# Finer pipelining of the feed-forward block: first activation-code block split by feature halves, last up-projection maximum taken earlier, and one chunk of the up product moved between engines

A Trainium2 kernel in raw Bass, reviewed for correctness before it was run.

## The reference

~~~python
import numpy as np
import jax
import jax.numpy as jnp
def _softmax(x, axis=-1):
    return jax.nn.softmax(x, axis=axis)
def _gelu(x):
    return jax.nn.gelu(x, approximate=True)
def _silu(x):
    return jax.nn.silu(x)
def _sigmoid(x):
    return jax.nn.sigmoid(x)
def _layernorm(x, axis=-1, eps=1e-05):
    m = jnp.mean(x, axis=axis, keepdims=True)
    v = jnp.var(x, axis=axis, keepdims=True)
    return (x - m) / jnp.sqrt(v + eps)
def _scatter_add(tgt, idx, src, axis=0):
    return tgt.at[idx].add(src)
def _segment_sum(src, seg, n):
    return jax.ops.segment_sum(src, seg, n)
kernel_name = 'mk_gps_d1_gnn_r8_1ba78e'
def setup_inputs(seed: int=0):
    np.random.seed(seed)
    _w = jnp.asarray
    def _rec_inputs():
        import jax
        import jax.numpy as jnp
        _gk = jax.random.key(seed)
        x = -0.0002117 + 1 * jax.random.normal(jax.random.fold_in(_gk, 1), (1250, 1024), jnp.float32)
        src = jax.random.randint(jax.random.fold_in(_gk, 2), (20000,), 0, 1250, jnp.int32)
        dst = jnp.minimum((1250 * jax.random.uniform(jax.random.fold_in(_gk, 3), (20000,)) ** 2.0).astype(jnp.int32), 9999)
        _o = jnp.argsort(dst, stable=True)
        src = src[_o]
        dst = dst[_o]
        return (x, src, dst)
    x, src, dst = _rec_inputs()
    def _L0_gnn_setup():
        import jax, jax.numpy as jnp
        import numpy as np
        N_NODES = 3125
        N_EDGES = 50000
        D = 1024
        def _sage_layer(h, edge_src, edge_dst, deg_inv, W_self, W_neigh, b):
            msg = h[edge_src]
            agg = jax.ops.segment_sum(msg, edge_dst, num_segments=h.shape[0])
            mean = agg * deg_inv[:, None]
            return h @ W_self + mean @ W_neigh + b
        key = jax.random.key(seed)
        ks = jax.random.split(key, 8)
        s = 1.0 / np.sqrt(D)
        return {'x': jax.random.normal(ks[0], (N_NODES, D), dtype=jnp.float32), 'edge_src': jax.random.randint(ks[1], (N_EDGES,), 0, N_NODES, dtype=jnp.int32), 'edge_dst': jax.random.randint(ks[2], (N_EDGES,), 0, N_NODES, dtype=jnp.int32), 'W_self0': jax.random.normal(ks[3], (D, D), dtype=jnp.float32) * s, 'W_neigh0': jax.random.normal(ks[4], (D, D), dtype=jnp.float32) * s, 'b0': jnp.zeros((D,), dtype=jnp.float32), 'W_self1': jax.random.normal(ks[5], (D, D), dtype=jnp.float32) * s, 'W_neigh1': jax.random.normal(ks[6], (D, D), dtype=jnp.float32) * s, 'b1': jnp.zeros((D,), dtype=jnp.float32)}
    _L0_gnn_all = _L0_gnn_setup()
    _L0_gnn_in = {k: v for k, v in _L0_gnn_all.items() if k in ('W_self0', 'W_neigh0', 'b0', 'W_self1', 'W_neigh1', 'b1')}
    del _L0_gnn_all
    def _L0_mix_setup():
        import jax, jax.numpy as jnp
        import numpy as np
        D_IN = 1024
        D_ATT = 1024
        D_OUT = 1024
        N, S = (8, 512)
        key = jax.random.key(seed)
        ks = jax.random.split(key, 5)
        sc_in = 1.0 / np.sqrt(D_IN)
        sc_att = 1.0 / np.sqrt(D_ATT)
        return {'x': jax.random.normal(ks[0], (N, S, D_IN), dtype=jnp.float32), 'Wq': jax.random.normal(ks[1], (D_IN, D_ATT), dtype=jnp.float32) * sc_in, 'bq': jnp.zeros((D_ATT,), dtype=jnp.float32), 'Wk': jax.random.normal(ks[2], (D_IN, D_ATT), dtype=jnp.float32) * sc_in, 'bk': jnp.zeros((D_ATT,), dtype=jnp.float32), 'Wv': jax.random.normal(ks[3], (D_IN, D_ATT), dtype=jnp.float32) * sc_in, 'bv': jnp.zeros((D_ATT,), dtype=jnp.float32), 'Wo': jax.random.normal(ks[4], (D_ATT, D_OUT), dtype=jnp.float32) * sc_att, 'bo': jnp.zeros((D_OUT,), dtype=jnp.float32)}
    _L0_mix_all = _L0_mix_setup()
    _L0_mix_in = {k: v for k, v in _L0_mix_all.items() if k in ('Wq', 'bq', 'Wk', 'bk', 'Wv', 'bv', 'Wo', 'bo')}
    del _L0_mix_all
    def _L0_ffn_setup():
        import jax, jax.numpy as jnp
        import numpy as np
        BLOCK = 32
        W_BITS = 4
        ACT_BITS = 16
        def act_qdq(x):
            qmax = 2.0 ** (ACT_BITS - 1) - 1.0
            scale = jnp.maximum(jnp.max(jnp.abs(x)) / qmax, 1e-12)
            return jnp.clip(jnp.round(x / scale), -qmax - 1.0, qmax) * scale
        def fixed_qdq_u16(x):
            scale = 1.0 / 65536.0
            return jnp.clip(jnp.round(x / scale), 0.0, 65535.0) * scale
        def lpbq_dequant(w):
            O, I = w.shape
            qmax = 2.0 ** (W_BITS - 1) - 1.0
            wb = w.reshape(O, I // BLOCK, BLOCK)
            s = jnp.maximum(jnp.max(jnp.abs(wb), axis=-1, keepdims=True) / qmax, 1e-12)
            wq = jnp.clip(jnp.round(wb / s), -qmax - 1.0, qmax) * s
            return wq.reshape(O, I)
        key = jax.random.key(seed)
        k1, k2, k3, k4 = jax.random.split(key, 4)
        B, S, H, I = (2, 512, 1024, 384)
        x = jax.random.normal(k1, (B, S, H), jnp.float32)
        w_gate = jax.random.normal(k2, (I, H), jnp.float32) * 0.02
        w_up = jax.random.normal(k3, (I, H), jnp.float32) * 0.02
        w_down = jax.random.normal(k4, (H, I), jnp.float32) * 0.02
        return {'x': x, 'w_gate': w_gate, 'w_up': w_up, 'w_down': w_down}
    _L0_ffn_all = _L0_ffn_setup()
    _L0_ffn_in = {k: v for k, v in _L0_ffn_all.items() if k in ('w_gate', 'w_up', 'w_down')}
    del _L0_ffn_all
    return {'x': x, 'src': src, 'dst': dst, 'L0_gnn_W_self0': _L0_gnn_in['W_self0'], 'L0_gnn_W_neigh0': _L0_gnn_in['W_neigh0'], 'L0_gnn_b0': _L0_gnn_in['b0'], 'L0_gnn_W_self1': _L0_gnn_in['W_self1'], 'L0_gnn_W_neigh1': _L0_gnn_in['W_neigh1'], 'L0_gnn_b1': _L0_gnn_in['b1'], 'L0_mix_Wq': _L0_mix_in['Wq'], 'L0_mix_bq': _L0_mix_in['bq'], 'L0_mix_Wk': _L0_mix_in['Wk'], 'L0_mix_bk': _L0_mix_in['bk'], 'L0_mix_Wv': _L0_mix_in['Wv'], 'L0_mix_bv': _L0_mix_in['bv'], 'L0_mix_Wo': _L0_mix_in['Wo'], 'L0_mix_bo': _L0_mix_in['bo'], 'L0_ffn_w_gate': _L0_ffn_in['w_gate'], 'L0_ffn_w_up': _L0_ffn_in['w_up'], 'L0_ffn_w_down': _L0_ffn_in['w_down']}
def reference(x, src, dst, L0_gnn_W_self0, L0_gnn_W_neigh0, L0_gnn_b0, L0_gnn_W_self1, L0_gnn_W_neigh1, L0_gnn_b1, L0_mix_Wq, L0_mix_bq, L0_mix_Wk, L0_mix_bk, L0_mix_Wv, L0_mix_bv, L0_mix_Wo, L0_mix_bo, L0_ffn_w_gate, L0_ffn_w_up, L0_ffn_w_down):
    import jax
    import jax.numpy as jnp
    def _L0_gnn_ref(x, edge_src, edge_dst, W_self0, W_neigh0, b0, W_self1, W_neigh1, b1):
        import jax, jax.numpy as jnp
        import numpy as np
        N_NODES = 3125
        N_EDGES = 50000
        D = 1024
        def _sage_layer(h, edge_src, edge_dst, deg_inv, W_self, W_neigh, b):
            msg = h[edge_src]
            agg = jax.ops.segment_sum(msg, edge_dst, num_segments=h.shape[0])
            mean = agg * deg_inv[:, None]
            return h @ W_self + mean @ W_neigh + b
        N = x.shape[0]
        deg = jax.ops.segment_sum(jnp.ones_like(edge_dst, dtype=x.dtype), edge_dst, num_segments=N)
        deg_inv = 1.0 / jnp.maximum(deg, 1.0)
        h = jax.nn.relu(_sage_layer(x, edge_src, edge_dst, deg_inv, W_self0, W_neigh0, b0))
        out = _sage_layer(h, edge_src, edge_dst, deg_inv, W_self1, W_neigh1, b1)
        return out
    def _L0_mix_ref(x, Wq, bq, Wk, bk, Wv, bv, Wo, bo):
        import jax, jax.numpy as jnp
        import numpy as np
        D_IN = 1024
        D_ATT = 1024
        D_OUT = 1024
        N, S = (8, 512)
        query = jnp.einsum('nsd,dh->nsh', x, Wq) + bq
        keyp = jnp.einsum('nsd,dh->nsh', x, Wk) + bk
        value = jnp.einsum('nsd,dh->nsh', x, Wv) + bv
        fmap = lambda t: jax.nn.elu(t) + 1.0
        Q = fmap(query)
        K = fmap(keyp)
        KV = jnp.sum(K * value, axis=1)
        Ksum = jnp.sum(K, axis=1)
        Z = 1.0 / (Q * Ksum[:, None, :] + 1e-06)
        V = Q * KV[:, None, :] * Z
        out = jnp.einsum('nsh,ho->nso', V, Wo) + bo
        return jax.nn.gelu(out)
    def _L0_ffn_ref(x, w_gate, w_up, w_down):
        import jax, jax.numpy as jnp
        import numpy as np
        BLOCK = 32
        W_BITS = 4
        ACT_BITS = 16
        def act_qdq(x):
            qmax = 2.0 ** (ACT_BITS - 1) - 1.0
            scale = jnp.maximum(jnp.max(jnp.abs(x)) / qmax, 1e-12)
            return jnp.clip(jnp.round(x / scale), -qmax - 1.0, qmax) * scale
        def fixed_qdq_u16(x):
            scale = 1.0 / 65536.0
            return jnp.clip(jnp.round(x / scale), 0.0, 65535.0) * scale
        def lpbq_dequant(w):
            O, I = w.shape
            qmax = 2.0 ** (W_BITS - 1) - 1.0
            wb = w.reshape(O, I // BLOCK, BLOCK)
            s = jnp.maximum(jnp.max(jnp.abs(wb), axis=-1, keepdims=True) / qmax, 1e-12)
            wq = jnp.clip(jnp.round(wb / s), -qmax - 1.0, qmax) * s
            return wq.reshape(O, I)
        x = act_qdq(x)
        up = act_qdq(x @ lpbq_dequant(w_up).T)
        gate = act_qdq(x @ lpbq_dequant(w_gate).T)
        sig = fixed_qdq_u16(jax.nn.sigmoid(gate))
        gate = act_qdq(gate * sig)
        o = act_qdq(gate * up)
        return o @ lpbq_dequant(w_down).T
    xn = _layernorm(x, axis=-1)
    x = x + _L0_gnn_ref(xn, src, dst, L0_gnn_W_self0, L0_gnn_W_neigh0, L0_gnn_b0, L0_gnn_W_self1, L0_gnn_W_neigh1, L0_gnn_b1) + _L0_mix_ref(xn[None], L0_mix_Wq, L0_mix_bq, L0_mix_Wk, L0_mix_bk, L0_mix_Wv, L0_mix_bv, L0_mix_Wo, L0_mix_bo)[0]
    x = x + _L0_ffn_ref(_layernorm(x, axis=-1)[None], L0_ffn_w_gate, L0_ffn_w_up, L0_ffn_w_down)[0]
    return x
_drawn_inputs = setup_inputs
def setup_inputs(seed=0):
    import zlib
    import numpy as np
    out = dict(_drawn_inputs(seed))
    spreads = {'L0_gnn_b0': (0.0, 0.1),
     'L0_gnn_b1': (0.0, 0.1),
     'L0_mix_bq': (0.0, 2.0),
     'L0_mix_bk': (0.0, 2.0),
     'L0_mix_bv': (0.0, 0.1),
     'L0_mix_bo': (0.0, 0.1)}
    factors = {'L0_mix_Wq': 39.176, 'L0_mix_Wk': 5.638, 'L0_mix_Wv': 3.717}
    for name, (base, spread) in spreads.items():
        noise = np.random.default_rng([zlib.crc32(name.encode()), seed]).standard_normal(out[name].shape)
        drawn = base * np.exp(spread * noise) if base else spread * noise
        out[name] = jnp.asarray(drawn.astype(out[name].dtype))
    for name, factor in factors.items():
        out[name] = (out[name] * factor).astype(out[name].dtype)
    return out
~~~

## The kernel before

This version passed the check below.

Parts that the change does not touch are left out, as marked.

~~~python
from contextlib import ExitStack
import concourse.bass as bass
from concourse import mybir
F32 = mybir.dt.float32
F16 = mybir.dt.float16
I32 = mybir.dt.int32
ALU = mybir.AluOpType
ACT = mybir.ActivationFunctionType
AX = mybir.AxisListType
ABSMAX = bass.bass_isa.ReduceOp.max
P = 128
MAGIC = 1.5 * 2.0 ** 23
XSCALE = 1024.0
S_H, MAX_S, S_FW, Q_X, Q_U, Q_G, Q_GS, Q_O, S_DN, TMP, TMP2, DFAC, INV_O, INV_S = (
    0, 1, 2, 4, 6, 8, 10, 12, 14, 16, 18, 20, 21, 22)
WO_, WN0, WN1, WS1 = range(4)
X2, MG, MGS, MU, MO = range(5)
class Steps:
    def __init__(self, eng, sem):
        self.eng, self.sem, self.k = eng, sem, 0
    def __call__(self, ins):
        self.k += 1
        ins.then_inc(self.sem, 1)
        self.eng.wait_ge(self.sem, self.k)
def build(nc, x, src, dst, Ws0, Wn0, b0, Ws1, Wn1, b1, Wq, bq, Wk, bk, Wv, bv, Wo, bo, wgate, wup, wdown, out):
    N, D = x.shape
    E = src.shape[0]
    I = wup.shape[0]
    KC = D // P
    NT = 10
    TP = N // NT
    NP = N + 6
    ET, EP = 160, E // 160
    EH = ET // 2
    NPC = 8
    CPP = ET // NPC
    CELLS = P * 12240
    NZ = 6
    IC = I // P
    BLK = 32
    NBLK = D // BLK
    NF = 3 * IC
    HD = D // 2
    NR = 4
    NCOLS = [(a, min(a + 512, N)) for a in range(0, N, 512)]
    FCOLS = [(a, a + 2 * TP) for a in range(0, N, 2 * TP)]
    NR_F = len(FCOLS)
    UG = [(m, r) for m in (1, 0) for r in range(NR_F)]
    OCOLS = [(0, TP), (TP, 4 * TP), (4 * TP, N)]
    assert E % ET == 0 and D % P == 0 and I % P == 0 and N % NT == 0 and EP == TP and (N + 3) * N <= CELLS
    ctx = ExitStack()
    with ctx:
        top = [16512]
        def region(nbytes):
            at = top[0]
            top[0] += -(-nbytes // 32) * 32
            assert top[0] <= 229312, top[0]
            return at
        def size(shape, dt):
            n = 4 if dt in (F32, I32) else 2
            for s in shape[1:]:
                n *= s
            return n
        def sb(name, shape, dt, offset=None):
# ... lines 65 to 75 left out
        RA = region(40192)
        RB = region(40960)
        RC = region(40960)
        RD = region(NT * NP * 2)
        RF = region(NR * 4096)
        RE = region(2 * 16384)
        RG = region(10240)
        RZ = top[0]
        xnT = sb("xnT", [P, KC, 2, NP], F16, RA)
        hT = sb("hT", [P, KC, 2, NP], F16, RA)
        x2nT = sb("x2nT", [P, KC, N], F32, RA)
        Sg = sb("Sg", [P, IC * N], F32, RA)
        o16 = sb("o16", [P, IC, 2, NP], F16, RA + 15040)
        x_all = sb("x_all", [P, NT, D], F32, RB)
        VT = sb("VT", [P, KC, 2, NP], F16, RB)
# ... lines 91 to 93 left out
        T = sb("T", [P, 2, N], F32, RC + 16384)
# ... lines 95 to 97 left out
        AT = sb("AT", [P, NT, NP], F16, RD)
        raw = sb("raw", [P, NR, D], F32, RF)
        xs2 = sb("xs2", [P, 2, D], F32, RF)
        U = sb("U", [P, IC * N], F32, RD)
        G = sb("G", [P, IC * N], F32, RD + 15008)
# ... lines 103 to 169 left out
        ps = ctx.enter_context(nc.psum_tensor("ps", [P, 4096], F32))
        ps16 = ps[:, :].bitcast(F16)
        def bank(b, n=1):
            return ps[:, b * 512:(b + n) * 512]
        def acc(par):
            return ps[:, par * 1536:par * 1536 + 1536]
        s_scr = nc.dram_tensor("s_scratch", (D, N), F32, kind="Internal").ap()
        diag_scr = nc.dram_tensor("diag_scratch", (P * (P + 1),), F32, kind="Internal").ap()
        key_scr = nc.dram_tensor("key_scratch", (E,), F32, kind="Internal").ap()
        at_scr = [nc.dram_tensor(f"at_scratch{b}", (CELLS, 1), F32, kind="Internal").ap() for b in range(2)]
        w_scr = nc.dram_tensor("w_scratch", (NF, P, 2 * D), F16, kind="Internal").ap()
        def sem(name):
            return ctx.enter_context(nc.semaphore(name))
# ... lines 183 to 213 left out
        h_hi, so_ok = sem("h_hi"), sem("so_ok")
        mm_done, mm_free, p_hi = sem("mm_done"), sem("mm_free"), sem("p_hi")
        ag_done = sem("ag_done")
        ag_free = [sem("ag_free0"), sem("ag_free1")]
        t_ok, hh_ok, hl_ok = sem("t_ok"), sem("hh_ok"), sem("hl_ok")
        b1_ok, m1_ok, gelu_ok = sem("b1_ok"), sem("m1_ok"), sem("gelu_ok")
        fw_max, fw_all, fw_s, fw_hi, fwt_done, fwt_free = (
            sem(n) for n in ("fw_max", "fw_all", "fw_s", "fw_hi", "fwt_done", "fwt_free"))
        ag1_done, ag1_half, ag1_free = sem("ag1_done"), sem("ag1_half"), sem("ag1_free")
        v2_ok, std2_ok, ln2_ok, xs2_ok, xt2_done, xt2_free = (
            sem(n) for n in ("v2_ok", "std2_ok", "ln2_ok", "xs2_ok", "xt2_done", "xt2_free"))
        qx_ok, s_ug_ok, c_lin, c_hi, c_lo = (sem(n) for n in ("qx_ok", "s_ug_ok", "c_lin", "c_hi", "c_lo"))
        ug_done, ug_free = sem("ug_done"), [sem("ug_free0"), sem("ug_free1")]
        g_step, g_round, gs_step, gs_round, u_step, u_round, o_step, o_round = (
            sem(n) for n in ("g_step", "g_round", "gs_step", "gs_round", "u_step", "u_round", "o_step", "o_round"))
        gate_ok, sig_ok, o_code, o_hi, o_lo = (sem(n) for n in ("gate_ok", "sig_ok", "o_code", "o_hi", "o_lo"))
        dn_done, dn_free = sem("dn_done"), sem("dn_free")
        def acc_of(c):
            return acc(c % 2)
        def turned_to(t):
            return bank(6 if t % 2 == 0 else 4, 2)
        NORMED = ((0, 2), (2, 5), (5, 8), (8, NT))
        TOGETHER = [(0, 0, 2), (0, 2, 6)] + [(g, 0, 4) for g in range(1, KC)]
        def sums_of(n):
            g, a, b = TOGETHER[n]
            at_n = bank(3) if n == 0 else bank(7)[:, 8 * (n % 2):8 * (n % 2) + 8]
            return at_n[:, a:b]
        def w_sums_of(w):
            return bank(7)[:, 32 + KC * w:32 + KC * (w + 1)]
        XW = (Wq, Wk, Wv, Ws0)
        MW = {WN0: Wn0, WO_: Wo, WN1: Wn1, WS1: Ws1}
        BQ, BK, BV, B0 = range(4)
        ring, at = [], {}
        def enter(*entry):
            at[entry] = len(ring)
            ring.append(entry)
        for i in range(4):
# ... lines 251 to 296 left out
        DEG_TILE = 33
        W_SUMS = {9: WN0, 29: WN1, 40: WS1}
        HALVES = ((WO_, 0), (WO_, 1), (WN0, 0), (WN0, 1), (WN1, 0), (WN1, 1), (WS1, 0), (WS1, 1))
# ... lines 300 to 303 left out
        PART_TILE = {13 + 2 * s: s for s in range(NT)}
# ... lines 305 to 310 left out
        SPLIT = TP // 16 * 16
# ... lines 312 to 317 left out
        def chunks(buf):
            return buf[:, :].rearrange("p (c n) -> p c n", c=IC)
        def cols(c):
            return slice(c * N, (c + 1) * N)
        def rows(t):
# ... lines 323 to 325 left out
        def _(sp):
# ... lines 327 to 356 left out
            with nc.allow_non_contiguous_dma(reason="biases, a feature on each partition"):
                for n, b in enumerate((bq, bk, bv, b0)):
                    sp.dma_start(bias[:, n, :], b.rearrange("(k p) -> p k", p=P)).then_inc(bias_in, 16)
            ahead = [NR]
            def load_ahead(n):
# ... lines 362 to 449 left out
        def _(pool):
            steps = Steps(pool, pool_step)
            pool.memset(ones32[:, :], 1.0).then_inc(pads_set, 1)
            pool.memset(neg_magic[:, :], -MAGIC)
            pool.memset(pos_magic[:, :], MAGIC)
# ... lines 455 to 458 left out
            pool.affine_select(out=ident16[:, :], in_=ident16[:, :], compare_op=ALU.not_equal, fill=1.0,
                               base=0, pattern=[[-1, P]], channel_multiplier=1)
            steps(pool.memset(once[:, :], 1.0))
            pool.affine_select(out=once[:, :], in_=once[:, :], compare_op=ALU.is_ge, fill=256.0,
                               base=0, pattern=[[1, EP]], channel_multiplier=-1)
            pool.iota(spare_c[:, :], pattern=[[1, 1]], base=N * N, channel_multiplier=1,
                      allow_small_or_imprecise_dtypes=True).then_inc(pads_set, 1)
            pool.memset(zeros[:, :], 0.0).then_inc(zeros_set, 1)
            def whole(e):
                pool.wait_ge(all_max, e + 1)
                pool.partition_all_reduce(ag[:, e:e + 1], am[:, e:e + 1], P, ABSMAX).then_inc(all_done, 1)
            def ffn_max(j):
                pool.wait_ge(fw_max, j + 1)
                pool.partition_all_reduce(ag_fw[:, j:j + 1], am_fw[:, j:j + 1], P, ABSMAX).then_inc(fw_all, 1)
            pool.wait_ge(zeros_set, 1)
            pool.wait_ge(x_in[NT - 1], 32)
            landed(pool, at["chunk", 0, 3])
            for b in range(2):
                for h in range(NZ):
                    pool.dma_start(at_scr[b].rearrange("(h p c) o -> h p (c o)", h=NZ, p=P)[h],
                                   zeros[:, :]).then_inc(zero_out[b], 16)
            for c in range(ET):
                if c % CPP == 0:
                    pool.wait_ge(cell_ok, c // CPP + 1)
                if c < 2:
                    pool.wait_ge(zero_out[c], 16 * NZ)
                else:
                    pool.wait_ge(scattered[c % 2], 16 * (c // 2))
                pool.indirect_dma_start(
                    out=at_scr[c % 2][:, :], out_offset=bass.IndirectOffsetOnAxis(ap=cell[:, c:c + 1], axis=0),
                    in_=copies[:, c:c + 1], in_offset=None, bounds_check=CELLS - 1, oob_is_err=True,
                    compute_op=ALU.add).then_inc(scattered[c % 2], 16)
            pool.wait_ge(b1_in, 16)
            for t in range(NT):
                pool.wait_ge(mm_free, NT + t + 1)
                pool.tensor_tensor(x_acc[:TP, t, :], x_acc[:TP, t, :], b1_b[:TP, :], ALU.add).then_inc(b1_ok, 1)
            for j in range(NF):
                ffn_max(j)
            for e in (X2, MG, MGS, MU, MO):
                whole(e)
        @block.scalar
        def _(act):
            steps = Steps(act, act_step)
            act.wait_ge(diag_set, 1)
            act.dma_start(diag_scr.rearrange("(p c) -> p c", p=P), diagonal[:, :]).then_inc(diag_out, 16)
            act.wait_ge(diag_out, 16)
            act.dma_start(ident32[:, :], diag_scr[0:P * P].rearrange("(p c) -> p c", p=P)).then_inc(ident_in, 16)
            def deviations(n):
                a, b = NORMED[n]
                act.wait_ge(var_ok, b)
                act.activation(ln[:TP, 1, a:b], ln[:TP, 0, a:b], ACT.Sqrt).then_inc(std_ok, 1)
            def xn_tile(t):
                act.wait_ge(ln_ok, 1 + [a <= t < b for a, b in NORMED].index(True))
                if t >= 2:
                    act.wait_ge(xt_done, t - 1)
                act.activation(xs[:TP, t % 2, :], x_all[:TP, t, :], ACT.Identity, bias=ln[:TP, 3, t:t + 1],
                               scale=ln[:TP, 0, t:t + 1]).then_inc(xs_ok, 1)
            def turned_hi(t):
                act.wait_ge(xt_done, t + 1)
# ... lines 518 to 521 left out
            def norms(n, of):
                g, a, b = TOGETHER[n]
                for i in of:
# ... lines 525 to 529 left out
                    else:
                        act.wait_ge(bias_in, 64)
                        ins = act.activation(squared[:, 0:KC], bias[:, (BV, B0)[i - 4], :], ACT.Square,
                                             accum_out=nq[:, g % 2, i:i + 1])
                    if i + 1 < b:
# ... lines 535 to 538 left out
            def chunk_hi(g, i):
# ... lines 540 to 543 left out
                act.activation(whl[:, i, 0, :, :].rearrange("p k n -> p (k n)"), raw[:, at["chunk", g, i] % NR, :], ACT.Copy,
                               scale=sc[:, g % 2, i:i + 1]).then_inc(w_hi, 1)
            def half_hi(w, part, j):
                r = at["half", w, part, j]
# ... lines 548 to 563 left out
            def ffn_hi(j):
# ... lines 565 to 568 left out
                act.activation(fw16[:, 0, :, :].rearrange("p k n -> p (k n)"), raw[:, r % NR, :], ACT.Copy,
                               scale=sv[:, S_FW:S_FW + 1]).then_inc(fw_hi, 1)
            def job(entry):
                kind, *of = entry
# ... lines 573 to 586 left out
            def s_out_tile(g):
# ... lines 588 to 590 left out
                act.activation((S_a, S_b)[g % 2][:, :], acc_of(4 * g + 3)[:, 0:N], ACT.Identity,
                               bias=bias[:, B0, g:g + 1],
                               scale=inv[:, g % 2, 3:4]).then_inc(xn_free[1], 1)
            deviations(0)
            xn_tile(0)
# ... lines 596 to 625 left out
            for g in range(KC):
# ... lines 627 to 630 left out
                act.activation(Qs[:, :], acc_of(4 * g)[:, 0:N], ACT.Identity,
                               bias=bias[:, BQ, g:g + 1], scale=inv[:, par, 0:1]).then_inc(xn_free[0], 1)
                if g + 1 < KC:
                    norms(g + 2, range(4) if g > 0 else (2, 3))
# ... lines 635 to 640 left out
                act.activation(T[:, 0, :], acc_of(4 * g + 1)[:, 0:N], ACT.Identity,
                               bias=bias[:, BK, g:g + 1], scale=inv[:, par, 1:2]).then_inc(xn_free[1], 1)
                act.wait_ge(k_min, g + 1)
                act.activation(T[:, 1, :], T[:, 1, :], ACT.Exp).then_inc(k_exp, 1)
# ... lines 645 to 660 left out
            for i in range(20):
# ... lines 662 to 664 left out
                behind_tile(i)
            def p_high(i, scale):
                h, t = divmod(i % 20, NT)
                act.wait_ge(mm_done, i + 1)
                act.activation(P16[:TP, t, 0, h * HD:(h + 1) * HD], half_bank(i)[:TP, :], ACT.Copy,
                               scale=scale).then_inc(p_hi, 1)
            for i in range(20, 40):
                p_high(i, 2.0 ** -15)
# ... lines 673 to 678 left out
                p_high(i, 2.0 ** -20)
                behind_tile(i)
            for i in range(60, 80):
                behind_tile(i)
            def second_norm(t):
                act.wait_ge(ln2_ok, t + 1)
                if t >= 2:
                    act.wait_ge(xt2_done, t - 1)
                act.activation(xs2[:TP, t % 2, :], x_acc[:TP, t, :], ACT.Identity, bias=ln[:TP, 3, t:t + 1],
                               scale=ln[:TP, 2, t:t + 1]).then_inc(xs2_ok, 1)
            def turned_x2(t):
                act.wait_ge(xt2_done, t + 1)
                act.activation(x2nT[:, :, rows(t)],
                               bank(6, 2).rearrange("p (k n) -> p k n", n=P)[:, :, 0:TP],
                               ACT.Copy).then_inc(xt2_free, 1)
            def code_high(r):
                a, b = FCOLS[r]
                act.wait_ge(c_lin, r + 1)
                act.activation(codeT[:, :, 0, a:b], x2nT[:, :, a:b], ACT.Identity,
                               bias=neg_magic[:, :]).then_inc(c_hi, 1)
            for t in range(NT):
                act.wait_ge(v2_ok, t + 1)
                act.activation(ln[:TP, 1, t:t + 1], ln[:TP, 0, t:t + 1], ACT.Sqrt).then_inc(std2_ok, 1)
                second_norm(t)
                if t + 1 < NT:
                    turned_x2(t)
            code_high(0)
            turned_x2(NT - 1)
            for r in range(1, NR_F):
                code_high(r)
            def ug_out(n):
                m, r = UG[n]
                lo, hi = FCOLS[r]
                act.wait_ge(ug_done, n + 1)
                for b in range(IC):
                    last = act.activation((U, G)[m][:, b * N + lo:b * N + hi],
                                          acc(n % 2)[:, b * 512:b * 512 + hi - lo],
                                          ACT.Copy, scale=s_ug[:, IC + IC * m + b:IC + IC * m + b + 1])
                last.then_inc(ug_free[n % 2], 1)
            act.wait_ge(s_ug_ok, 1)
            for n in range(NR_F):
                ug_out(n)
            def round_code(buf, s, sem_out):
                act.activation(buf, buf, ACT.Identity, bias=pos_magic[:, :], scale=sv[:, s + 1:s + 2]).then_inc(sem_out, 1)
            act.wait_ge(g_step, 1)
            for c in range(1, IC):
                round_code(G[:, cols(c)], Q_G, g_round)
            for c in range(IC):
                act.wait_ge(gate_ok, c + 1)
                steps(act.activation(Sg[:, cols(c)], G[:, cols(c)], ACT.Sigmoid))
                act.activation(Sg[:, cols(c)], Sg[:, cols(c)], ACT.Identity, bias=pos_magic[:, :],
                               scale=65536.0).then_inc(sig_ok, 1)
                ug_out(NR_F + c)
            act.wait_ge(gs_step, 1)
            for c in range(1, IC):
                round_code(G[:, cols(c)], Q_GS, gs_round)
            ug_out(2 * NR_F - 2)
            ug_out(2 * NR_F - 1)
            act.wait_ge(u_step, 1)
            for c in range(1, IC):
                round_code(U[:, cols(c)], Q_U, u_round)
            act.wait_ge(o_step, 1)
            for r, (a, b) in enumerate(OCOLS):
                if r == 0:
                    act.wait_ge(o_code, 1)
                else:
                    act.activation(chunks(G)[:, :, a:b], chunks(G)[:, :, a:b], ACT.Identity, bias=pos_magic[:, :],
                                   scale=sv[:, Q_O + 1:Q_O + 2]).then_inc(o_round, 1)
                    act.wait_ge(o_round, r)
                act.activation(o16[:, :, 0, a:b], chunks(G)[:, :, a:b], ACT.Identity,
                               bias=neg_magic[:, :]).then_inc(o_hi, 1)
        @block.tensor
        def _(pe):
            pe.wait_ge(ident_in, 16)
            def turn_xn(t):
# ... lines 754 to 760 left out
            def sums(n):
# ... lines 762 to 765 left out
                elif n >= 3:
                    pe.wait_ge(scale_ok, n - 1)
                pe.matmul(sums_of(n), ones32[:, :], nq[:, g % 2, a:b], start=True, stop=True).then_inc(sums_ok, 1)
            def w_sums(w):
                worked(pe, at["norm", w, KC - 1])
                pe.matmul(w_sums_of(w), ones32[:, :], mw[:, w, :], start=True, stop=True).then_inc(w_sums_ok, 1)
            def columns(c, n, k0=0, k1=KC):
                i = c % 4
                a, b = NCOLS[n]
# ... lines 775 to 913 left out
            for t in range(NT):
# ... lines 915 to 918 left out
                for h in range(2):
                    for s in range(NT):
                        for part in range(2):
                            mm = pe.matmul(ag1_banks(t, h), AT[:TP, s, t * TP:t * TP + P],
                                           P16[:TP, s, part, h * HD:(h + 1) * HD],
                                           start=(s == 0 and part == 0), stop=(s == NT - 1 and part == 1))
                    if h == 0 and t == NT - 1:
                        mm.then_inc(ag1_half, 1)
                mm.then_inc(ag1_done, 1)
                if t > 0:
                    turn_x2(t - 1)
            pe.wait_ge(ag1_free, NT + 1)
            for n, (m, r) in enumerate(UG):
                if n == 1:
                    turn_x2(NT - 1)
                lo, hi = FCOLS[r]
                pe.wait_ge(c_lo, r + 1)
                if n >= 2:
                    pe.wait_ge(ug_free[n % 2], n // 2)
                for b in range(IC):
                    if r == 0:
                        pe.wait_ge(w9_in[IC + IC * m + b], 16)
                    for k in range(KC):
                        for wp, ap in ((0, 0), (0, 1), (1, 0)):
                            mm = pe.matmul(acc(n % 2)[:, b * 512:b * 512 + hi - lo],
                                           w9(IC + IC * m + b, wp, slice(k * P, (k + 1) * P)),
                                           codeT[:, k, ap, lo:hi], start=(k == 0 and wp == 0 and ap == 0),
                                           stop=(k == KC - 1 and wp == 1))
                mm.then_inc(ug_done, 1)
            pe.wait_ge(ug_free[0], NR_F)
            pe.wait_ge(ug_free[1], NR_F)
            for j in range(IC):
                pe.wait_ge(w9_in[j], 16)
            for r, (a, b) in enumerate(OCOLS):
                pe.wait_ge(o_lo, r + 1)
                for t in range(a // TP, b // TP):
                    wide = P if b == N or (t + 1) * TP < b else TP
                    for c in range(2):
                        i = 2 * t + c
                        if i >= 6:
                            pe.wait_ge(dn_free, i - 5)
                        for k in range(IC):
                            for ap, wp in ((0, 0), (0, 1), (1, 0)):
                                mm = pe.matmul(bank(i % 6)[:wide, :], o16[:, k, ap, t * TP:t * TP + wide],
                                               w9(k, wp, slice(c * HD, (c + 1) * HD)),
                                               start=(k == 0 and wp == 0 and ap == 0),
                                               stop=(k == IC - 1 and ap == 1))
                        mm.then_inc(dn_done, 1)
        @block.vector
        def _(dve):
# ... lines 969 to 1010 left out
            def chunk_lo(g, i):
                c = 4 * g + i
                dve.wait_ge(w_hi, c + 1)
                dve.scalar_tensor_tensor(whl[:, i, 1, :, :].rearrange("p k n -> p (k n)"), raw[:, at["chunk", g, i] % NR, :],
                                         sc[:, g % 2, i:i + 1], whl[:, i, 0, :, :].rearrange("p k n -> p (k n)"),
                                         ALU.mult, ALU.subtract).then_inc(raw_free[at["chunk", g, i] % NR], 1)
            def turned_lo(t):
                dve.wait_ge(xt_hi, t + 1)
                dve.tensor_tensor(xnT[:, :, 1, rows(t)], turned_to(t).rearrange("p (k n) -> p k n", n=P)[:, :, 0:TP],
                                  xnT[:, :, 0, rows(t)], ALU.subtract).then_inc(xt_free, 1)
            def cells(p):
                if p == 0:
# ... lines 1023 to 1078 left out
            def degrees(a, b, n):
                dve.wait_ge(deg_done, n)
                dve.tensor_scalar(dinvb[:, a:b], bank(6, 2)[:, 0:b - a], 1.0, None, ALU.max).then_inc(deg_free, 1)
            def q_part(g):
                dve.wait_ge(xn_free[0], 2 * g + 1)
# ... lines 1084 to 1107 left out
            def v_low(g):
                dve.wait_ge(v_hi, g + 1)
                dve.tensor_tensor(VT[:, g, 1, 0:N], Qs[:, :], VT[:, g, 0, 0:N], ALU.subtract).then_inc(v_lo, 1)
            def weight_scale(w):
                dve.wait_ge(w_sums_ok, w + 1)
# ... lines 1113 to 1142 left out
            def ffn_split(j):
# ... lines 1144 to 1148 left out
                steps(dve.tensor_reduce(am1[:, :], bm[:, :], AX.X, ALU.max))
                dve.tensor_tensor(am_fw[:, j:j + 1], am_fw[:, j:j + 1], am1[:, :], ALU.max).then_inc(fw_max, 1)
                steps(dve.tensor_scalar(bs[:, :], bm[:, :], 1 / 7.0, 1e-12, ALU.mult, ALU.max))
                steps(dve.reciprocal(bi[:, :], bs[:, :]))
# ... lines 1153 to 1160 left out
                dve.scalar_tensor_tensor(fw16[:, 1, :, :].rearrange("p k n -> p (k n)"), flat,
                                         sv[:, S_FW:S_FW + 1], fw16[:, 0, :, :].rearrange("p k n -> p (k n)"),
                                         ALU.mult, ALU.subtract).then_inc(raw_free[r % NR], 1)
            def ffn_turned(j):
                dve.wait_ge(fwt_done, j + 1)
# ... lines 1166 to 1231 left out
            mix_out(19)
            def p_low(i, scale):
                h, t = divmod(i % 20, NT)
                at_p = slice(h * HD, (h + 1) * HD)
                dve.wait_ge(p_hi, i - 19)
                dve.scalar_tensor_tensor(P16[:TP, t, 1, at_p], half_bank(i)[:TP, :], scale, P16[:TP, t, 0, at_p],
                                         ALU.mult, ALU.subtract).then_inc(mm_free, 1)
            for i in range(20, 40):
                p_low(i, 2.0 ** -15)
# ... lines 1241 to 1263 left out
            def h_low(g):
                dve.wait_ge(hh_ok, g + 1)
                dve.scalar_tensor_tensor(hT[:, g, 1, 0:N], Tg[:, g % 2, :], 0.0, hT[:, g, 0, 0:N], ALU.max,
                                         ALU.subtract).then_inc(hl_ok, 1)
            for g in range(KC):
                dve.wait_ge(ag_done, g + 1)
                if g == 0:
                    dve.memset(hT[:, :, :, N:NP], 0.0)
                par = (g + 1) % 2
                dve.tensor_tensor(Tg[:, g % 2, :], acc(par)[:, 0:N], dinvb[:, :], ALU.mult).then_inc(ag_free[par], 1)
                dve.wait_ge(ag_free[par], g // 2 + 1)
                dve.wait_ge(s_in[g % 2], 16 * (g // 2 + 1))
# ... lines 1276 to 1279 left out
                if g >= KC - IC:
                    r = at["down", g - (KC - IC)]
                    landed(dve, r)
                    dve.tensor_reduce(am3[:, g - (KC - IC):g - (KC - IC) + 1], raw[:, r % NR, :], AX.X, ALU.max,
                                      apply_absolute_value=True).then_inc(raw_free[r % NR], 1)
                if g + 1 < KC:
                    h_low(g)
# ... lines 1287 to 1309 left out
            for t in range(NT):
# ... lines 1311 to 1321 left out
                else:
                    for h in range(2):
# ... lines 1324 to 1328 left out
                        if h == 0:
                            dve.tensor_reduce(amax2[:TP, 0, NT:NT + 1], part, AX.X, ALU.max)
                            dve.tensor_reduce(amax2[:TP, 1, NT:NT + 1], part, AX.X, ALU.min)
                    row = part
                steps(last)
                steps(dve.bn_aggr(mv[:TP, t, :], stats2[:TP, :, :].rearrange("p a b -> p (a b)")))
                dve.tensor_scalar(ln[:TP, 0, t:t + 1], mv[:TP, t, 1:2], 1e-5, None, ALU.add).then_inc(v2_ok, 1)
                dve.tensor_reduce(amax2[:TP, 0, t:t + 1], row, AX.X, ALU.max)
                last = dve.tensor_reduce(amax2[:TP, 1, t:t + 1], row, AX.X, ALU.min)
                if t + 1 == NT:
                    steps(last)
                    dve.tensor_tensor(amax2[:TP, 0, t:t + 1], amax2[:TP, 0, t:t + 1], amax2[:TP, 0, NT:NT + 1], ALU.max)
                    dve.tensor_tensor(amax2[:TP, 1, t:t + 1], amax2[:TP, 1, t:t + 1], amax2[:TP, 1, NT:NT + 1], ALU.min)
                dve.wait_ge(std2_ok, t + 1)
# ... lines 1343 to 1347 left out
                                    ln[:TP, 2, :].unsqueeze(1).to_broadcast([TP, 2, NT]), ALU.mult))
            steps(dve.tensor_tensor(amax2[:TP, :, 0:NT], amax2[:TP, :, 0:NT],
                                    ln[:TP, 3, :].unsqueeze(1).to_broadcast([TP, 2, NT]), ALU.add))
            def whole_max(e, of, axes=AX.X):
                dve.tensor_reduce(am[:, e:e + 1], of, axes, ALU.max, apply_absolute_value=True).then_inc(all_max, 1)
                dve.wait_ge(all_done, e + 1)
            def code_step(e, of, s, times, sem_out, axes=AX.X):
                whole_max(e, of, axes)
                steps(dve.tensor_scalar(sv[:, s:s + 1], ag[:, e:e + 1], 1 / 32767.0, 1e-12 * times, ALU.mult, ALU.max))
                dve.reciprocal(sv[:, s + 1:s + 2], sv[:, s:s + 1]).then_inc(sem_out, 1)
                dve.wait_ge(sem_out, 1)
            def code(buf, s, rounded=False):
                if not rounded:
                    steps(dve.tensor_scalar(buf, buf, sv[:, s + 1:s + 2], MAGIC, ALU.mult, ALU.add))
            code_step(X2, amax2[:, :, 0:NT], Q_X, 1.0, qx_ok, AX.XY)
            def code_lin(r):
                a, b = FCOLS[r]
                dve.wait_ge(xt2_free, 2 * (r + 1))
                dve.tensor_scalar(x2nT[:, :, a:b], x2nT[:, :, a:b], sv[:, Q_X + 1:Q_X + 2], MAGIC, ALU.mult,
                                  ALU.add).then_inc(c_lin, 1)
            def code_low(r):
                a, b = FCOLS[r]
                dve.wait_ge(c_hi, r + 1)
                dve.scalar_tensor_tensor(codeT[:, :, 1, a:b], x2nT[:, :, a:b], MAGIC, codeT[:, :, 0, a:b],
                                         ALU.subtract, ALU.subtract).then_inc(c_lo, 1)
            code_lin(0)
            dve.tensor_scalar(s_ug[:, :], i_fw[:, :], sv[:, Q_X:Q_X + 1], None, ALU.mult).then_inc(s_ug_ok, 1)
            for r in range(NR_F):
                if r + 1 < NR_F:
                    code_lin(r + 1)
                code_low(r)
            def max_of(buf, c):
                return dve.tensor_reduce(omax[:, 2, c:c + 1], buf[:, cols(c)], AX.X, ALU.max,
                                         apply_absolute_value=True)
            def ug_max(n):
                m, r = UG[n]
                lo, hi = FCOLS[r]
                dve.wait_ge(ug_free[n % 2], n // 2 + 1)
                return dve.tensor_reduce(omax[:, m, IC * r:IC * (r + 1)], chunks((U, G)[m])[:, :, lo:hi], AX.X,
                                         ALU.max, apply_absolute_value=True)
            for n in range(NR_F):
                last = ug_max(n)
            steps(last)
            code_step(MG, omax[:, 1, :], Q_G, 1.0, g_step)
            for c in range(IC):
                if c > 0:
                    dve.wait_ge(g_round, c)
                code(G[:, cols(c)], Q_G, rounded=c > 0)
                dve.tensor_scalar(G[:, cols(c)], G[:, cols(c)], MAGIC, sv[:, Q_G:Q_G + 1], ALU.subtract,
                                  ALU.mult).then_inc(gate_ok, 1)
            dve.wait_ge(gate_ok, IC)
            dve.memset(o16[:, :, :, N:NP], 0.0)
            for c in range(IC):
                dve.wait_ge(sig_ok, c + 1)
                steps(dve.tensor_scalar(Sg[:, cols(c)], Sg[:, cols(c)], MAGIC + 65535.0, MAGIC, ALU.min, ALU.max))
                steps(dve.scalar_tensor_tensor(G[:, cols(c)], Sg[:, cols(c)], MAGIC, G[:, cols(c)], ALU.subtract,
                                               ALU.mult))
                last = max_of(G, c)
                ug_max(NR_F + c)
            steps(last)
            code_step(MGS, omax[:, 2, 0:IC], Q_GS, 65536.0, gs_step)
            for c in range(IC):
                if c > 0:
                    dve.wait_ge(gs_round, c)
                code(G[:, cols(c)], Q_GS, rounded=c > 0)
                steps(dve.tensor_scalar(G[:, cols(c)], G[:, cols(c)], MAGIC, None, ALU.subtract))
            ug_max(2 * NR_F - 2)
            steps(ug_max(2 * NR_F - 1))
            code_step(MU, omax[:, 0, :], Q_U, 1.0, u_step)
            steps(dve.tensor_scalar(sv[:, TMP:TMP + 1], sv[:, Q_GS:Q_GS + 1], sv[:, Q_U:Q_U + 1], 1 / 65536.0,
                                    ALU.mult, ALU.mult))
            steps(dve.tensor_scalar(sv[:, TMP2:TMP2 + 1], sv[:, TMP:TMP + 1], 1 / 32767.0, None, ALU.mult))
            for c in range(IC):
                if c > 0:
                    dve.wait_ge(u_round, c)
                code(U[:, cols(c)], Q_U, rounded=c > 0)
                steps(dve.scalar_tensor_tensor(G[:, cols(c)], U[:, cols(c)], MAGIC, G[:, cols(c)], ALU.subtract,
                                               ALU.mult))
                last = max_of(G, c)
            steps(last)
            whole_max(MO, omax[:, 2, 0:IC])
            steps(dve.tensor_scalar(sv[:, Q_O:Q_O + 1], ag[:, MO:MO + 1], sv[:, TMP2:TMP2 + 1], 1e-12,
                                    ALU.mult, ALU.max))
            steps(dve.reciprocal(sv[:, TMP2:TMP2 + 1], sv[:, Q_O:Q_O + 1]))
            dve.tensor_scalar(sv[:, Q_O + 1:Q_O + 2], sv[:, TMP2:TMP2 + 1], sv[:, TMP:TMP + 1], None,
                              ALU.mult).then_inc(o_step, 1)
            dve.wait_ge(o_step, 1)
            def o_low(r):
                a, b = OCOLS[r]
                dve.wait_ge(o_hi, r + 1)
                dve.scalar_tensor_tensor(o16[:, :, 1, a:b], chunks(G)[:, :, a:b], MAGIC, o16[:, :, 0, a:b],
                                         ALU.subtract, ALU.subtract).then_inc(o_lo, 1)
            a, b = OCOLS[0]
            dve.tensor_scalar(chunks(G)[:, :, a:b], chunks(G)[:, :, a:b], sv[:, Q_O + 1:Q_O + 2], MAGIC, ALU.mult,
                              ALU.add).then_inc(o_code, 1)
            steps(dve.tensor_scalar(sv[:, S_DN:S_DN + 1], i_fw[:, 0:1], sv[:, Q_O:Q_O + 1], None, ALU.mult))
            for r in range(len(OCOLS)):
                o_low(r)
            for i in range(2 * NT):
# ... lines 1447 to 1451 left out
_INS = ["x", "src", "dst", "L0_gnn_W_self0", "L0_gnn_W_neigh0", "L0_gnn_b0", "L0_gnn_W_self1",
        "L0_gnn_W_neigh1", "L0_gnn_b1", "L0_mix_Wq", "L0_mix_bq", "L0_mix_Wk", "L0_mix_bk", "L0_mix_Wv",
        "L0_mix_bv", "L0_mix_Wo", "L0_mix_bo", "L0_ffn_w_gate", "L0_ffn_w_up", "L0_ffn_w_down"]
_OUTS = [((1250, 1024), "float32")]
def kernel(**inputs):
# ... lines 1457 to 1462 left out
    for name in _INS:
        a = _np.ascontiguousarray(inputs[name])
        arrays[f"in_{name}_dram"] = a
        args.append(nc.dram_tensor(f"in_{name}_dram", a.shape, _mybir.dt.from_np(a.dtype), kind="ExternalInput").ap())
    for i, (shape, dtype) in enumerate(_OUTS):
        dt = _mybir.dt.from_np(_np.dtype(dtype))
        args.append(nc.dram_tensor(f"out_{i}_dram", shape, dt, kind="ExternalOutput").ap())
# ... lines 1470 to 1474 left out
~~~

## The change

The change shortens the serial stretches of the quantised feed-forward block. The first column block of activation codes is made in two feature halves, so the gate matmuls can start once half of the contraction is ready. The maximum over the last up-projection block is taken straight from PSUM and scaled afterwards, so it need not wait for the evacuation to SBUF. The last chunk of the up codes is rounded fully on ScalarE and multiplied into G on GpSimd while VectorE handles the other two chunks.

~~~diff
--- before.py
+++ after.py
@@ -45,8 +45,9 @@
     NCOLS = [(a, min(a + 512, N)) for a in range(0, N, 512)]
     FCOLS = [(a, a + 2 * TP) for a in range(0, N, 2 * TP)]
     NR_F = len(FCOLS)
     UG = [(m, r) for m in (1, 0) for r in range(NR_F)]
+    PIECES = [(0, 0, KC // 2), (0, KC // 2, KC)] + [(r, 0, KC) for r in range(1, NR_F)]
     OCOLS = [(0, TP), (TP, 4 * TP), (4 * TP, N)]
     assert E % ET == 0 and D % P == 0 and I % P == 0 and N % NT == 0 and EP == TP and (N + 3) * N <= CELLS
     ctx = ExitStack()
     with ctx:
@@ -225,8 +226,9 @@
         qx_ok, s_ug_ok, c_lin, c_hi, c_lo = (sem(n) for n in ("qx_ok", "s_ug_ok", "c_lin", "c_hi", "c_lo"))
         ug_done, ug_free = sem("ug_done"), [sem("ug_free0"), sem("ug_free1")]
         g_step, g_round, gs_step, gs_round, u_step, u_round, o_step, o_round = (
             sem(n) for n in ("g_step", "g_round", "gs_step", "gs_round", "u_step", "u_round", "o_step", "o_round"))
+        u_last = sem("u_last")
         gate_ok, sig_ok, o_code, o_hi, o_lo = (sem(n) for n in ("gate_ok", "sig_ok", "o_code", "o_hi", "o_lo"))
         dn_done, dn_free = sem("dn_done"), sem("dn_free")
         def acc_of(c):
             return acc(c % 2)
@@ -493,10 +495,14 @@
                 pool.wait_ge(mm_free, NT + t + 1)
                 pool.tensor_tensor(x_acc[:TP, t, :], x_acc[:TP, t, :], b1_b[:TP, :], ALU.add).then_inc(b1_ok, 1)
             for j in range(NF):
                 ffn_max(j)
-            for e in (X2, MG, MGS, MU, MO):
+            for e in (X2, MG, MGS, MU):
                 whole(e)
+            c = IC - 1
+            pool.wait_ge(u_round, 1)
+            pool.tensor_tensor(G[:, cols(c)], U[:, cols(c)], G[:, cols(c)], ALU.mult).then_inc(u_last, 1)
+            whole(MO)
         @block.scalar
         def _(act):
             steps = Steps(act, act_step)
             act.wait_ge(diag_set, 1)
@@ -690,23 +696,25 @@
                 act.wait_ge(xt2_done, t + 1)
                 act.activation(x2nT[:, :, rows(t)],
                                bank(6, 2).rearrange("p (k n) -> p k n", n=P)[:, :, 0:TP],
                                ACT.Copy).then_inc(xt2_free, 1)
-            def code_high(r):
+            def code_high(n):
+                r, k0, k1 = PIECES[n]
                 a, b = FCOLS[r]
-                act.wait_ge(c_lin, r + 1)
-                act.activation(codeT[:, :, 0, a:b], x2nT[:, :, a:b], ACT.Identity,
+                act.wait_ge(c_lin, n + 1)
+                act.activation(codeT[:, k0:k1, 0, a:b], x2nT[:, k0:k1, a:b], ACT.Identity,
                                bias=neg_magic[:, :]).then_inc(c_hi, 1)
             for t in range(NT):
                 act.wait_ge(v2_ok, t + 1)
                 act.activation(ln[:TP, 1, t:t + 1], ln[:TP, 0, t:t + 1], ACT.Sqrt).then_inc(std2_ok, 1)
                 second_norm(t)
                 if t + 1 < NT:
                     turned_x2(t)
-            code_high(0)
+            for n in range(3):
+                code_high(n)
             turned_x2(NT - 1)
-            for r in range(1, NR_F):
-                code_high(r)
+            for n in range(3, len(PIECES)):
+                code_high(n)
             def ug_out(n):
                 m, r = UG[n]
                 lo, hi = FCOLS[r]
                 act.wait_ge(ug_done, n + 1)
@@ -734,9 +742,13 @@
                 round_code(G[:, cols(c)], Q_GS, gs_round)
             ug_out(2 * NR_F - 2)
             ug_out(2 * NR_F - 1)
             act.wait_ge(u_step, 1)
-            for c in range(1, IC):
+            c = IC - 1
+            steps(act.activation(U[:, cols(c)], U[:, cols(c)], ACT.Identity, bias=pos_magic[:, :],
+                                 scale=sv[:, Q_U + 1:Q_U + 2]))
+            act.activation(U[:, cols(c)], U[:, cols(c)], ACT.Identity, bias=neg_magic[:, :]).then_inc(u_round, 1)
+            for c in range(1, IC - 1):
                 round_code(U[:, cols(c)], Q_U, u_round)
             act.wait_ge(o_step, 1)
             for r, (a, b) in enumerate(OCOLS):
                 if r == 0:
@@ -931,15 +943,18 @@
             for n, (m, r) in enumerate(UG):
                 if n == 1:
                     turn_x2(NT - 1)
                 lo, hi = FCOLS[r]
-                pe.wait_ge(c_lo, r + 1)
+                if r > 0:
+                    pe.wait_ge(c_lo, r + 2)
                 if n >= 2:
                     pe.wait_ge(ug_free[n % 2], n // 2)
                 for b in range(IC):
                     if r == 0:
                         pe.wait_ge(w9_in[IC + IC * m + b], 16)
                     for k in range(KC):
+                        if n == 0 and b == 0 and k % (KC // 2) == 0:
+                            pe.wait_ge(c_lo, k // (KC // 2) + 1)
                         for wp, ap in ((0, 0), (0, 1), (1, 0)):
                             mm = pe.matmul(acc(n % 2)[:, b * 512:b * 512 + hi - lo],
                                            w9(IC + IC * m + b, wp, slice(k * P, (k + 1) * P)),
                                            codeT[:, k, ap, lo:hi], start=(k == 0 and wp == 0 and ap == 0),
@@ -1359,24 +1374,26 @@
             def code(buf, s, rounded=False):
                 if not rounded:
                     steps(dve.tensor_scalar(buf, buf, sv[:, s + 1:s + 2], MAGIC, ALU.mult, ALU.add))
             code_step(X2, amax2[:, :, 0:NT], Q_X, 1.0, qx_ok, AX.XY)
-            def code_lin(r):
+            def code_lin(n):
+                r, k0, k1 = PIECES[n]
                 a, b = FCOLS[r]
                 dve.wait_ge(xt2_free, 2 * (r + 1))
-                dve.tensor_scalar(x2nT[:, :, a:b], x2nT[:, :, a:b], sv[:, Q_X + 1:Q_X + 2], MAGIC, ALU.mult,
+                dve.tensor_scalar(x2nT[:, k0:k1, a:b], x2nT[:, k0:k1, a:b], sv[:, Q_X + 1:Q_X + 2], MAGIC, ALU.mult,
                                   ALU.add).then_inc(c_lin, 1)
-            def code_low(r):
+            def code_low(n):
+                r, k0, k1 = PIECES[n]
                 a, b = FCOLS[r]
-                dve.wait_ge(c_hi, r + 1)
-                dve.scalar_tensor_tensor(codeT[:, :, 1, a:b], x2nT[:, :, a:b], MAGIC, codeT[:, :, 0, a:b],
+                dve.wait_ge(c_hi, n + 1)
+                dve.scalar_tensor_tensor(codeT[:, k0:k1, 1, a:b], x2nT[:, k0:k1, a:b], MAGIC, codeT[:, k0:k1, 0, a:b],
                                          ALU.subtract, ALU.subtract).then_inc(c_lo, 1)
             code_lin(0)
             dve.tensor_scalar(s_ug[:, :], i_fw[:, :], sv[:, Q_X:Q_X + 1], None, ALU.mult).then_inc(s_ug_ok, 1)
-            for r in range(NR_F):
-                if r + 1 < NR_F:
-                    code_lin(r + 1)
-                code_low(r)
+            for n in range(len(PIECES)):
+                if n + 1 < len(PIECES):
+                    code_lin(n + 1)
+                code_low(n)
             def max_of(buf, c):
                 return dve.tensor_reduce(omax[:, 2, c:c + 1], buf[:, cols(c)], AX.X, ALU.max,
                                          apply_absolute_value=True)
             def ug_max(n):
@@ -1411,19 +1428,27 @@
                     dve.wait_ge(gs_round, c)
                 code(G[:, cols(c)], Q_GS, rounded=c > 0)
                 steps(dve.tensor_scalar(G[:, cols(c)], G[:, cols(c)], MAGIC, None, ALU.subtract))
             ug_max(2 * NR_F - 2)
-            steps(ug_max(2 * NR_F - 1))
+            lo, hi = FCOLS[NR_F - 1]
+            dve.wait_ge(ug_done, 2 * NR_F)
+            steps(dve.tensor_reduce(omax[:, 0, IC * (NR_F - 1):], acc(1).rearrange("p (b n) -> p b n", n=512)[:, :, 0:hi - lo],
+                                    AX.X, ALU.max, apply_absolute_value=True))
+            steps(dve.tensor_tensor(omax[:, 0, IC * (NR_F - 1):], omax[:, 0, IC * (NR_F - 1):], s_ug[:, IC:2 * IC],
+                                    ALU.mult))
             code_step(MU, omax[:, 0, :], Q_U, 1.0, u_step)
             steps(dve.tensor_scalar(sv[:, TMP:TMP + 1], sv[:, Q_GS:Q_GS + 1], sv[:, Q_U:Q_U + 1], 1 / 65536.0,
                                     ALU.mult, ALU.mult))
             steps(dve.tensor_scalar(sv[:, TMP2:TMP2 + 1], sv[:, TMP:TMP + 1], 1 / 32767.0, None, ALU.mult))
             for c in range(IC):
-                if c > 0:
-                    dve.wait_ge(u_round, c)
-                code(U[:, cols(c)], Q_U, rounded=c > 0)
-                steps(dve.scalar_tensor_tensor(G[:, cols(c)], U[:, cols(c)], MAGIC, G[:, cols(c)], ALU.subtract,
-                                               ALU.mult))
+                if c + 1 < IC:
+                    if c > 0:
+                        dve.wait_ge(u_round, c + 1)
+                    code(U[:, cols(c)], Q_U, rounded=c > 0)
+                    steps(dve.scalar_tensor_tensor(G[:, cols(c)], U[:, cols(c)], MAGIC, G[:, cols(c)], ALU.subtract,
+                                                   ALU.mult))
+                else:
+                    dve.wait_ge(u_last, 1)
                 last = max_of(G, c)
             steps(last)
             whole_max(MO, omax[:, 2, 0:IC])
             steps(dve.tensor_scalar(sv[:, Q_O:Q_O + 1], ag[:, MO:MO + 1], sv[:, TMP2:TMP2 + 1], 1e-12,
~~~

## The check

The check is the build for the chip, then a run in the instruction-level simulator with its race detector on. The run must end, and the outputs must be finite and agree with the reference within bounds. The ways it can end:

A. it passes
B. a data race: two accesses to the same memory (SBUF, PSUM or DRAM) that nothing orders, a PSUM bank conflict among them
C. a semaphore race: a wait that different increments can meet, or an increment or clear that is not ordered with a wait and can change what the wait sees
D. deadlock or hang: instructions wait on each other for ever, whether the build finds the cycle, the simulator stops, or the run times out
E. NaN or inf turns up in an output or on the way
F. wrong values: finite, but they differ from the reference by more than the check allows
G. a read of memory that was never written or still holds another tile's data, or an access out of bounds
H. the build refuses the kernel: no space, an operand or instruction that the hardware rules do not allow, or a check of the builder such as low-precision accumulation
I. the chip stops the program with an error

## The review, before the run

**Last up block (n = 9): least trusted.** In the old code `steps(ug_max(2 * NR_F - 1))` waited for `ug_free[1] >= 5`. That wait told VectorE that ScalarE had finished `ug_out(9)`. The new code waits only for `ug_done >= 10`, which is PE's increment, and `ug_out(9)` waits for the same value. Two things depended on the lost edge.

1. U in SBUF.
 - `ug_out(9)` writes columns 1000:1250 of each chunk of U.
 - VectorE later runs `code(U[:, cols(c)], Q_U, rounded=c > 0)` for c = 0 with no wait, reading and rewriting U[0:1250] in place.
 - VectorE's waits between `ug_done` and that instruction are its own `steps`, `all_done >= 4` (GpSimd, which at that point depends only on `all_max`) and its own `u_step`. None follows from ScalarE finishing `ug_out(9)`.
 - `ug_max(2 * NR_F - 2)` waits on `ug_free[0] >= 5`, which covers block 8 only.
 - So ScalarE's write of U columns 1000:1250 and VectorE's access to them are unordered. In practice the partition all-reduce probably leaves time, but no semaphore proves it.
 - Chunk 1 is safe, because VectorE waits for `u_round >= 2`.
 - ScalarE's own rounding of chunk 2 also reads what `ug_out(9)` just wrote. `u_step` no longer implies that write is complete, so this same-engine dependency has lost its semaphore too. Elsewhere the kernel guards such pairs with `steps` or `act.wait_ge(o_round, r)`.

2. PSUM banks 3 to 5.
 - The new `tensor_reduce` reads `acc(1)` across three banks while `ug_out(9)` reads the same banks. Both are released by `ug_done = 10`, and VectorE gets there just after `ug_out(8)`, when ScalarE starts `ug_out(9)`.
 - The Trainium skill's page on PSUM says two engines in the same bank and quadrant collide, reads against reads included.
 - The other visible paired reads are serialised, for example `dve.wait_ge(p_hi, i - 19)` and `dve.wait_ge(xt_hi, t + 1)`.

**Code pieces.**
- NR_F = 5, so there are six pieces, and `c_lin`, `c_hi` and `c_lo` each reach 6.
- PE waits for `c_lo` 1 at k = 0 and 2 at k = 4 of the first group, then r + 2 = 3..6. Each value matches the piece needed.
- For m = 0, r = 0 there is no wait, but PE has already seen 6.

**Deadlock in the pieces.**
- ScalarE does pieces 0..2 before `turned_x2(9)`; these need `c_lin` 1..3 and `xt2_free` 4, while 9 are available.
- PE's `turn_x2(9)` comes after group 0, which needs only `c_lo` 2, and VectorE reaches that without tile 9.
- Piece 5 needs `xt2_free >= 10`, which comes after that turn. There is no cycle.

**GpSimd chunk.**
- `u_round` 1 is chunk 2 and 2 is chunk 1; the waits match, and all increments come from ScalarE in order.
- GpSimd reads G chunk 2 after `all_max >= 4`, which follows VectorE's last `steps` on it.
- VectorE waits for `u_last` before `max_of(G, 2)`.
- `whole(MO)` follows the multiply, and VectorE's MO maximum follows `u_last`, so there is no cycle. Both operands are in SBUF.

**Numerics.**
- Adding and then subtracting MAGIC in two ScalarE passes gives the same integer code as the old subtract.
- Taking the absolute maximum before a positive scale gives the same value as after it.
- `s_ug[:, IC:2 * IC]` is the m = 0 slice, and `omax[:, 0, 12:]` has three columns.

**Later reuse.** PE's down-projection waits for both `ug_free` counts and for `o_lo`, so it does not overwrite `acc(1)` early. Sg and o16 over x2nT are ordered through `g_step` and VectorE program order with its waits.

Chances: A 5%, B 89%, C 1%, D 1%, E 0.5%, F 1%, G 0.5%, H 1%, I 1%.

Forecast: B

## The result

The version failed with a data race.

~~~text
PsumBankConflict: PSUM bank conflict (core 0): Activation READ(ps) and the earlier DVE READ(ps) both use PSUM bank 3, partitions 0-31, and nothing orders them: the earlier instruction is DVE instruction #1009 and engine Activation is only synchronized with DVE instructions through #1003. Two engines may not access one 2048-byte PSUM bank within the same 32-partition quadrant at the same time, reads included and whether or not their bytes overlap (here partitions 0-127 on DVE and 0-127 on Activation): the bank is one single-ported RAM per partition and the hardware does not arbitrate. On trn2 the NEFF runs to completion and NRT reports TRAINIUM_NC_ERROR_TYPE_PSUM_COLLISION (NRT_EXEC_COMPLETED_WITH_ERR, code 1004), a colliding read can return corrupted data and a colliding Activation or DVE write is mostly dropped; measured for every pairing of a PE write, an Activation read or write and a DVE read or write in one block, clean across quadrants and across banks. Order the two with a semaphore wait, or put them on different banks. (neuron-cc's scheduler fences such pairs, in a pass concourse does not run; Tile serializes the accesses to each PSUM bank.)
Prior Instruction I-10706 : DVE TensorReduce wait:S[ug_done]>=10 out=[dt.float32@omax_115_set+12:[[45, 128], [1, 3]]] in=[dt.float32@ps_set+1536:[[4096, 128], [512, 3], [1, 250]]] op=AluOpType.max axis=AxisListType.X apply_absolute_value=True  update:S[dve_step]++1
Current Instruction I-2119 : ACT Activation wait:S[ug_done]>=10 out=[dt.float32@U_66_set+1000:[[3750, 128], [1, 250]]] in=[dt.float32@ps_set+1536:[[4096, 128], [1, 250]], 0, dt.float32@s_ug_126_set+3:[[9, 128], [1, 1]], 0] func=ActivationFunctionType.Copy 
~~~

## The repair

A later version passed the same check. Against the failing version:

~~~diff
--- before.py
+++ after.py
@@ -1423,24 +1423,19 @@
                 ug_max(NR_F + c)
             steps(last)
             code_step(MGS, omax[:, 2, 0:IC], Q_GS, 65536.0, gs_step)
             for c in range(IC):
                 if c > 0:
                     dve.wait_ge(gs_round, c)
                 code(G[:, cols(c)], Q_GS, rounded=c > 0)
                 steps(dve.tensor_scalar(G[:, cols(c)], G[:, cols(c)], MAGIC, None, ALU.subtract))
             ug_max(2 * NR_F - 2)
-            lo, hi = FCOLS[NR_F - 1]
-            dve.wait_ge(ug_done, 2 * NR_F)
-            steps(dve.tensor_reduce(omax[:, 0, IC * (NR_F - 1):], acc(1).rearrange("p (b n) -> p b n", n=512)[:, :, 0:hi - lo],
-                                    AX.X, ALU.max, apply_absolute_value=True))
-            steps(dve.tensor_tensor(omax[:, 0, IC * (NR_F - 1):], omax[:, 0, IC * (NR_F - 1):], s_ug[:, IC:2 * IC],
-                                    ALU.mult))
+            steps(ug_max(2 * NR_F - 1))
             code_step(MU, omax[:, 0, :], Q_U, 1.0, u_step)
             steps(dve.tensor_scalar(sv[:, TMP:TMP + 1], sv[:, Q_GS:Q_GS + 1], sv[:, Q_U:Q_U + 1], 1 / 65536.0,
                                     ALU.mult, ALU.mult))
             steps(dve.tensor_scalar(sv[:, TMP2:TMP2 + 1], sv[:, TMP:TMP + 1], 1 / 32767.0, None, ALU.mult))
             for c in range(IC):
                 if c + 1 < IC:
                     if c > 0:
                         dve.wait_ge(u_round, c + 1)
                     code(U[:, cols(c)], Q_U, rounded=c > 0)
~~~

## Why

**The fault.** `ug_out(9)` on ScalarE and the new maximum on VectorE read the same PSUM banks, and nothing orders one against the other.

NR_F is 5, so UG has ten blocks and the last is n = 9, m = 0, r = 4. It uses `acc(n % 2)`, that is `acc(1)`, which starts at float 1536 and covers banks 3 to 5. On ScalarE, `ug_out(9)` does `act.wait_ge(ug_done, n + 1)`, so it waits for 10. It then copies three column blocks of `acc(1)` into U.

On VectorE the changed code does `dve.wait_ge(ug_done, 2 * NR_F)`, which is also 10. It then reduces `acc(1).rearrange("p (b n) -> p b n", n=512)[:, :, 0:hi - lo]`. One PE increment releases both engines, and neither waits for the other.

The message shows this pair. The VectorE instruction waits for `S[ug_done]>=10` and reads from `ps_set+1536` with counts 3 by 250. The ScalarE instruction has the same wait, reads 250 columns from `ps_set+1536`, and writes `U_66_set+1000`. It uses `s_ug_126_set+3`, which is `IC + IC*m + b` for m = 0 and b = 0, so it is the first of the three activations in `ug_out(9)`.

The gap from #1003 to #1009 fits the code. ScalarE's last wait on VectorE before this point is `act.wait_ge(gs_step, 1)`, met by the reciprocal inside `code_step(MGS, ...)`. After that reciprocal VectorE issues:
- two instructions for c = 0 of the GS loop;
- one each for c = 1 and c = 2;
- the reduction in `ug_max(2 * NR_F - 2)`;
- the new reduction, which is the sixth.

**What the old line did.** `ug_max(9)` waits for `ug_free[1]` to reach 9 // 2 + 1 = 5. That count is reached only when the last activation of `ug_out(9)` completes. The old maximum read U in SBUF, so VectorE never touched `acc(1)` there.

The wait also ordered VectorE's later in-place use of U. In the failing version `code(U[:, cols(c)], Q_U, rounded=c > 0)` for c = 0 has no wait on `ug_out(9)`, although that function writes columns 1000 to 1250 of each chunk. This second unordered pair follows from the code. The run stopped at the bank conflict and did not report it.

**The repair.** It removes the `ug_done` wait, the PSUM reduction and the multiply by `s_ug`, and puts back `steps(ug_max(2 * NR_F - 1))`. VectorE's read of PSUM is gone, and its work on U again follows `ug_free[1]` at 5. This is a cure: the overlapping access no longer exists and the lost ordering is back. The price is that the maximum waits for the evacuation again.

The other parts of the change are left as they were: the `PIECES` split, the `u_round` order, the two ScalarE passes on chunk 2 and the GpSimd multiply with `u_last`. The later version passed with them, so none of them caused the failure.

**Not settled.** Keeping the early maximum would need at least three orderings: ScalarE's `ug_out(9)` after the reduction, VectorE's rounding of U after `ug_free[1]` at 5, and ScalarE's own rounding of chunk 2 after its `ug_out(9)`, which `u_step` no longer implies. This was not run. No run shows whether the U hazard alone would have been reported.

## On a chip

Yes, it can do harm: by the Trainium skill's page on PSUM, a ScalarE read and a VectorE read of one bank and quadrant at the same time raise `PSUM_COLLISION`, the run ends with status 1004, and the colliding readers mostly get wrong data. Here one semaphore value releases both engines, so an overlap is possible, but no chip run of this kernel is shown.

## The review in hindsight

The review was right in letter and in cause. The deciding step was to ask what the dropped wait had guaranteed: it noted that the old line waited for `ug_free[1] >= 5`, and that the new code "waits only for `ug_done >= 10`, which is PE's increment, and `ug_out(9)` waits for the same value". From there it named banks 3 to 5 and the rule that reads against reads also collide, which is the pair the tool printed.

The review did not say which pair would be reported first. It listed the U hazard in SBUF first and the PSUM banks second. In VectorE's program order the PSUM reduction comes before any rounding of U, so the bank conflict was the one to expect first. Its clearance of the pieces and of the GpSimd chunk agrees with the later version, which passed with both.

## What to carry to other kernels

When a change replaces a wait on a consumer's "done" semaphore with a wait on the producer's, list everything the old wait ordered, including later uses of the consumer's output buffer. Two engines released by the same increment are not ordered against each other by it. In PSUM that matters even if both only read, because ScalarE and VectorE may not access one bank and quadrant at the same time. Where one engine reads a result from PSUM that another engine evacuates, the two accesses need a semaphore between them wherever they share a bank and quadrant.
